# A change to a kernel

A Trainium2 kernel in Tile. Each change is traced through the code before it is run; then its result is given, and at the end why.

## The inputs

From the reference program:

~~~python
kernel_name = 'mk_hybrid_d1_jaxref_r4_895a68'
~~~

The reference program's inputs, by name, type and shape:

~~~text
L0_attn_a_x: float32 [2, 2048, 256]
L0_attn_a_wq: float32 [256, 256]
L0_attn_a_wk: float32 [256, 256]
L0_attn_a_wv: float32 [256, 256]
L0_attn_a_wo: float32 [256, 256]
L0_attn_b_Wqk: float32 [256, 512]
L0_attn_b_bqk: float32 [512]
L0_attn_b_Wgate: float32 [256, 16]
L0_attn_b_bgate: float32 [16]
L0_attn_b_Wproj: float32 [256, 256]
L0_attn_b_bproj: float32 [256]
L0_ffn_gate_w: float32 [8, 256]
L0_ffn_w1: float32 [8, 256, 256]
L0_ffn_w2: float32 [8, 256, 256]
~~~

## The kernel

This version passes the check below. Parts that the changes do not touch are left out, as marked.

~~~python
from contextlib import ExitStack
import concourse.bass as bass
import concourse.tile as tile
from concourse import mybir
from concourse._compat import with_exitstack
F32 = mybir.dt.float32
I32 = mybir.dt.int32
BF16 = mybir.dt.bfloat16
AF = mybir.ActivationFunctionType
ALU = mybir.AluOpType
AX = mybir.AxisListType
PSUM = bass.MemoryType.PSUM
DRAM = bass.MemoryType.DRAM
P = 128
# ... lines 15 to 17 left out
GT = 4
# ... lines 19 to 35 left out
NW = 4
# ... lines 37 to 98 left out
def hybrid_kernel(ctx: ExitStack, tc: tile.TileContext, x, wq, wk, wv, wo, wqk, bqk, wgate, bgate, wproj, bproj,
# ... lines 100 to 104 left out
    def constants(pool, place, dtype, queue):
        o, n = at[place]
        t = pool.tile([P, n], dtype, name=f"cst_{place}")
        queue.dma_start(out=t, in_=consts[:, o : o + n])
# ... lines 109 to 112 left out
    def weight(src, name, cols, queue, pool=cpool):
        t = pool.tile([P, NC, cols], F32, name=name)
        queue.dma_start(out=t, in_=src.rearrange("(c p) n -> p c n", p=P))
# ... lines 116 to 148 left out
        for to, n in ((0, C4), (C4, P - C4)):
# ... lines 150 to 195 left out
    def call(of, g, name, *args):
        if g in of:
            getattr(of[g], name)(*args)
# ... lines 199 to 202 left out
    def linear_attention(route):
        with ExitStack() as st:
            one = st.enter_context(tc.tile_pool(name="la_one", bufs=1))
# ... lines 206 to 220 left out
            class Group:
                def __init__(self, g):
                    self.g, self.begun = g, {}
# ... lines 224 to 242 left out
                def feature(self, dst, of):
                    r, e = self.begun.pop(of)
                    nc.vector.scalar_tensor_tensor(dst, e, 1.0, r, ALU.min, ALU.add)
                def keys(self, hf):
# ... lines 247 to 250 left out
                    self.begun["k"] = self.project(wk_sb, hf)
# ... lines 252 to 256 left out
                def queries(self, hf):
                    if hf == 0:
                        self.qT = pool.tile([P, 2, GW], F32, name="qT", tag="qT", bufs=1)
                    self.begun["q"] = self.project(wq_sb, hf)
# ... lines 261 to 310 left out
            class Tile:
# ... lines 312 to 335 left out
                def values(self):
                    own, tok = groups[self.g], self.tok
                    v_ps = mm.tile([P, D], F32, name="v_ps", tag="mm")
                    for c in range(NC):
                        nc.tensor.matmul(v_ps, own.xnT[:, c, tok], wv_sb[:, c, :], start=(c == 0), stop=(c == NC - 1))
                    self.vm = vm = vms[(self.g * GT + self.i) % 3]
                    for par in range(2):
                        to = vm[:, par * D : par * D + D].rearrange("p (q s e) -> p q s e", s=2, e=HD)
                        nc.scalar.copy(to[:, :, par, :],
                                       v_ps.rearrange("p (q s e) -> p q s e", s=2, e=HD)[:, :, par, :])
                    k_ps = mm.tile([P, NC, P], F32, name="kt_ps", tag="mm")
                    for hf in range(2):
                        nc.tensor.transpose(k_ps[:, hf, :], own.kT[:, hf, tok], ident)
                    self.kt = pool.tile([P, NC, P], F32, name="k_tok", tag="k_tok")
                    nc.scalar.copy(self.kt, k_ps)
# ... lines 351 to 389 left out
            def slot(g, i, now, last):
                coming, behind, past = g + 1, g + 2, g - 1
                if now:
                    now.scores()
                if i == 1:
                    call(groups, coming, "key_sums", 1)
                elif i == 2:
                    call(groups, coming, "products", 1)
                elif i == 3:
                    call(groups, coming, "divide")
                if now:
                    now.masks()
                    now.values()
# ... lines 403 to 409 left out
                elif i == 1:
                    call(routes, past - 1, "pairs")
                elif i == 2:
                    call(routes, past - 1, "ranks")
                elif g < NG - 1:
# ... lines 415 to 422 left out
                elif i == 1:
                    call(routes, past, "normalize", range(GT))
                    call(groups, coming, "queries", 0)
                elif i == 2:
                    call(routes, past, "transposes", "ACT")
                    call(groups, coming, "normalizers")
                elif g < NG - 1:
# ... lines 430 to 437 left out
                elif g == NG - 1 and i == 3:
# ... lines 439 to 445 left out
                elif i == 1:
# ... lines 447 to 449 left out
                elif i == 2:
# ... lines 451 to 455 left out
            with tc.manual_schedule(engines=ORDERED):
                warm(mm, zeros, 5)
                own, then = (groups.setdefault(g, Group(g)) for g in range(2))
# ... lines 459 to 470 left out
                then.norm.scale()
# ... lines 472 to 474 left out
                then.normalize(range(GT))
                then.transposes()
# ... lines 477 to 480 left out
                for g in range(NG):
                    for i in range(GT):
                        now = Tile(g, i)
                        slot(g, i, now, last)
                        last = now
# ... lines 486 to 580 left out
    def experts(acc, name, rows, score):
        with ExitStack() as st:
            pool = st.enter_context(tc.tile_pool(name=f"mx_{name}", bufs=2))
            one = st.enter_context(tc.tile_pool(name=f"mo_{name}", bufs=1))
# ... lines 585 to 670 left out
            slot = one.tile([P, 2 * P], I32, name="slot")
            nc.vector.tensor_scalar_add(slot, s_ps.rearrange("p h t -> p (h t)"), -1.0)
            parts_i = one.tile([P, 2, 2 * P], I32, name="parts_i")
            nc.vector.tensor_scalar(parts_i[:, 0, :], slot, 2, None, ALU.arith_shift_right)
            nc.vector.tensor_scalar(parts_i[:, 1, :], slot, GT - 1, None, ALU.bitwise_and)
# ... lines 676 to 784 left out
                            tc.declare_no_dep(add.ins, other.ins, reason="rows of one expert's slots differ")
                        for other in added:
                            tc.add_manual_dep(add.ins, other.ins.name, landed, reason="sums of the expert before")
                        follow(add, reads[-1:])
                        adds.append(add)
                added = adds
                gather((2, 3, 3, 3, 3, 3, 1, 0)[e])
            return added
    def windowed_attention(src, added, route):
        src_t = src[0:N, :].rearrange("(g n p) d -> g p n d", p=P, n=GT)
        with ExitStack() as st:
            one = st.enter_context(tc.tile_pool(name="wa_one", bufs=1))
            pool = st.enter_context(tc.tile_pool(name="wa", bufs=2))
            kpool = st.enter_context(tc.tile_pool(name="wa_k", bufs=2))
            mm = st.enter_context(tc.tile_pool(name="wa_mm", bufs=4, space=PSUM))
            sc = st.enter_context(tc.tile_pool(name="wa_sc", bufs=1, space=PSUM))
            vms = []
            for n in range(3):
                vm = one.tile([P, GT, 2, H4 // 2, 2, HD], F32, name=f"wvm{n}")
                nc.gpsimd.memset(vm, 0.0)
                vms.append(vm)
            cbs = []
            for n in range(2):
                cb = one.tile([P, P], F32, name=f"cb{n}")
                nc.gpsimd.memset(cb[:, 0:R4], 1.0)
                cbs.append(cb)
            bq = one.tile([P, 2], F32, name="bq")
            nc.vector.tensor_scalar(bq, con("parity_q"), bf_sb[:, 0:1], None, ALU.mult)
            class Group:
                def __init__(self, g):
                    self.g, self.first = g, g % BG == 0
                    self.past = groups.get(g - 1)
                def begin(self):
                    self.norm = Norm(pool, xg[self.g])
                def normalize(self, on_scalar=()):
                    self.xn = pool.tile([P, GT, XR], F32, name="wa_xn", tag="xn", bufs=1)
                    self.norm.apply_scalar(self.xn, on_scalar)
                    for i in range(GT):
                        if i not in on_scalar:
                            self.norm.apply(self.xn, i)
                def add_bias(self):
                    nc.gpsimd.tensor_tensor(xg[self.g], xg[self.g], bproj_sb.unsqueeze(1).to_broadcast([P, GT, D]),
                                            ALU.add)
                def transposes(self, copies="ACT"):
                    self.xnT = transposed(pool, mm, self.xn, copies)
                    self.tk = kpool.tile([P, GT, TOK], F32, name="tk", tag="tk")
                    self.own = self.tk[:, :, D4 + C4 : D4 + D]
                def by_token(self, i):
                    ps = mm.tile([P, TOK], F32, name="tk_ps", tag="mm")
                    for c in range(NC):
                        nc.tensor.matmul(ps, self.xnT[:, c, i * P : (i + 1) * P], wt_sb[:, c, :],
                                         start=(c == 0), stop=(c == NC - 1))
                    nc.vector.tensor_tensor(self.tk[:, i, :], ps, bt_sb, ALU.add)
                def by_channel(self, m):
                    ps = mm.tile([P, GW], F32, name="wqk_ps", tag="mm")
                    for c in range(NC):
                        nc.tensor.matmul(ps, wf_sb[:, c, m, :], self.xnT[:, c, :], start=(c == 0), stop=(c == NC - 1))
                    if m == 0:
                        self.qm = pool.tile([P, 2, GW], F32, name="wqm", tag="wqm")
                        for par in range(2):
                            o = at["parity_q"][0] + par
                            nc.scalar.activation(self.qm[:, par, :], ps, AF.Identity, bias=bq[:, par : par + 1],
                                                 scale=cst[:, o : o + 1])
                    else:
                        nc.scalar.activation(self.kT[:, PAD : PAD + GW], ps, AF.Identity, bias=bf_sb[:, 1:2])
                def keys_before(self):
                    self.kT = kpool.tile([P, PAD + GW], F32, name="wkT", tag="wkT")
                    if self.first:
                        nc.gpsimd.memset(self.kT[:, 0:PAD], 0.0)
                    else:
                        nc.gpsimd.tensor_copy(self.kT[:, 0:PAD], self.past.kT[:, GW : GW + PAD])
                def shifts(self, a=0, z=GT, third=nc.sync):
                    own, past = self.own, self.past
                    if a == 0:
                        self.ks = kpool.tile([P, GT, NW - 1, D4], F32, name="ks", tag="ks")
                        if self.first:
                            nc.gpsimd.memset(self.ks[0:32, 0], 0.0)
                    ks = self.ks
                    for w in range(1, NW):
                        queue = third if w == NW - 1 else nc.sync
# ... lines 865 to 871 stand in the diff
                    tk = self.tk
                    vm = vms[self.g % 3]
                    pairs = tk[:, :, D4 : D4 + C4].rearrange("p i (q s e) -> p i q s e", s=2, e=HD)
                    for par in range(2):
                        nc.gpsimd.tensor_copy(vm[:, :, par, :, par, :], pairs[:, :, :, par, :])
                    self.vb = vb = kpool.tile([P, GT, 2, H4 // 2, 2, HD], F32, name="wvb", tag="wvb")
                    nc.sync.dma_start(out=vb[64:P], in_=vm[0:64])
                    nc.sync.dma_start(out=vb[0:64, 1:GT], in_=vm[64:P, 0 : GT - 1])
                    if self.first:
                        nc.gpsimd.memset(vb[0:64, 0], 0.0)
                    else:
                        nc.sync.dma_start(out=vb[0:64, 0], in_=vms[(self.g - 1) % 3][64:P, GT - 1])
                def gates_begin(self, a=0, z=GT):
                    if a == 0:
                        self.gl = pool.tile([P, GT, H], F32, name="gl", tag="gl")
                    gl, n = self.gl[:, a:z], z - a
                    gm = pool.tile([P, GT], F32, name="gm", tag="gm")[:, a:z]
                    logits = self.tk[:, a:z, D4 + D : TOK]
                    nc.vector.reduce_max(gm, logits, axis=AX.X)
                    nc.vector.tensor_tensor(gl, logits, gm.unsqueeze(2).to_broadcast([P, n, H]), ALU.subtract)
                    nc.scalar.activation(gl, gl, AF.Exp)
                def gates_end(self, a=0, z=GT):
                    gl, n = self.gl[:, a:z], z - a
                    gs = pool.tile([P, GT], F32, name="gs", tag="gs")[:, a:z]
                    nc.vector.reduce_sum(gs, gl, axis=AX.X)
                    nc.vector.reciprocal(gs, gs)
                    nc.vector.tensor_tensor(gl, gl, gs.unsqueeze(2).to_broadcast([P, n, H]), ALU.mult)
                def multiply(self, i, engine=nc.gpsimd):
                    if i == 0:
                        self.s4 = pool.tile([P, GT, NW, NH4], F32, name="s4", tag="s4")
                        self.prs = {}
                    self.prs[i] = pr = pool.tile([P, NW, D4], F32, name="pr4", tag="pr4", bufs=4)
                    q = self.tk[:, i, 0:D4]
                    engine.tensor_tensor(pr[:, 0, :], q, self.own[:, i, :], ALU.mult)
                    engine.tensor_tensor(pr[:, 1:NW, :], q.unsqueeze(1).to_broadcast([P, NW - 1, D4]), self.ks[:, i],
                                         ALU.mult)
                def sum_scores(self, i):
                    nc.vector.reduce_sum(self.s4[:, i].rearrange("p w h -> p (w h)"),
                                         self.prs[i].rearrange("p w (h d) -> p (w h) d", d=HD), axis=AX.X)
                def softmax_begin(self, a=0, z=GT):
                    s4, n = self.s4[:, a:z], z - a
                    if a == 0:
                        if self.first:
                            s4e = s4[:, 0, 1:NW, :].rearrange("p w h -> p (w h)")
                            nc.vector.tensor_tensor(s4e, s4e, con("shift"), ALU.add)
                        self.m4 = pool.tile([P, GT, NH4], F32, name="m4", tag="m4")
                    m4 = self.m4[:, a:z]
                    nc.vector.reduce_max(m4, s4.rearrange("p i w h -> p i h w"), axis=AX.X)
                    nc.vector.tensor_tensor(s4, s4, m4.unsqueeze(2).to_broadcast([P, n, NW, NH4]), ALU.subtract)
                    nc.scalar.activation(s4, s4, AF.Exp, scale=0.25)
                def softmax_end(self, a=0, z=GT):
                    s4, m4, n = self.s4[:, a:z], self.m4[:, a:z], z - a
                    nc.vector.reduce_sum(m4, s4.rearrange("p i w h -> p i h w"), axis=AX.X)
                    nc.vector.reciprocal(m4, m4)
                    nc.vector.tensor_tensor(m4, m4, self.gl[:, a:z, H4:H], ALU.mult)
                    nc.vector.tensor_tensor(s4, s4, m4.unsqueeze(2).to_broadcast([P, n, NW, NH4]), ALU.mult)
                    if a == 0:
                        self.og = pool.tile([P, GT, D4], F32, name="og", tag="og")
                        self.pvs = {}
                def weigh_values(self, i, engine=nc.gpsimd):
                    s4 = self.s4
                    self.pvs[i] = pv = pool.tile([P, D4, NW], F32, name="pv4", tag="pr4", bufs=4)
                    engine.tensor_tensor(pv[:, :, 0].rearrange("p (h d) -> p h d", d=HD),
                                         s4[:, i, 0, :].unsqueeze(2).to_broadcast([P, NH4, HD]),
                                         self.own[:, i, :].rearrange("p (h d) -> p h d", d=HD), ALU.mult)
                    engine.tensor_tensor(
                        pv[:, :, 1:NW].rearrange("p (h d) w -> p w h d", d=HD),
                        s4[:, i, 1:NW, :].unsqueeze(3).to_broadcast([P, NW - 1, NH4, HD]),
                        self.ks[:, i].rearrange("p w (h d) -> p w h d", d=HD), ALU.mult)
                def sum_values(self, i):
                    nc.vector.reduce_sum(self.og[:, i, :], self.pvs[i], axis=AX.X)
            class Tile:
                def __init__(self, g, i):
                    self.g, self.i, self.t = g, i, (g % BG) * GT + i
                    self.pts = {}
                def scores(self):
                    i, t = self.i, self.t
                    kT, qm = groups[self.g].kT, groups[self.g].qm
                    tok = slice(i * P, (i + 1) * P)
                    k0 = PAD + i * P
# ... lines 952 to 1014 left out
                    c_ps = mm.tile([P, 2, P], F32, name="c_ps", tag="mm")
                    nc.tensor.transpose(c_ps[:, 0, :], og[:, self.i, 0:P], ident)
                    nc.tensor.transpose(c_ps[:, 1, :], self.cb, ident)
                    self.cT = pool.tile([P, 2, P], F32, name="cT", tag="cT")
                    nc.scalar.copy(self.cT, c_ps)
                def values(self):
                    g, i, t, pts = self.g, self.i, self.t, self.pts
                    vb = groups[g].vb
                    def va(back):
                        n = g * GT + i - back
                        return vms[n // GT % 3][:, n % GT]
                    o_ps = mm.tile([P, P], F32, name="wo_ps", tag="mm")
                    nc.tensor.transpose(o_ps[0:R4, :], groups[g].og[:, i, P:D4], ident)
                    def weigh(pair, par, v, p, q, start):
                        nc.tensor.matmul(o_ps[R4 + 32 * pair : R4 + 32 * pair + 32, q],
                                         v[:, par, pair].rearrange("p s e -> p (s e)"), p, start=start, stop=True,
                                         skip_group_check=True)
                    everyone = slice(0, P)
                    far = [(0, 2 - n, pts[0][:, n, :]) for n in range(3) if t >= 2 - n]
                    far += [(1, 1 - n, pts[1][:, n, :]) for n in range(2) if t >= 1 - n]
                    near = [(par, half) for par in range(2) for half in range(2)]
                    for k in range(5):
                        if k < len(far):
                            par, back, p = far[k]
                            weigh(0, par, va(back), p, everyone, k == 0)
                        if k < 4:
                            par, half = near[k]
                            q = slice(64 * half, 64 * half + 64)
                            for pair, pt in ((1, pts[1][:, 2 + par, q]), (2, pts[2][:, par, q])):
                                weigh(pair, par, va(0) if half else vb[:, i], pt, q, k == 0)
                    nc.vector.tensor_tensor(self.cT[:, 1, :], o_ps, self.cT[:, 1, :], ALU.mult)
                def project(self):
                    y_ps = mm.tile([P, D], F32, name="pj_ps", tag="mm")
                    for c in range(NC):
                        nc.tensor.matmul(y_ps, self.cT[:, c, :], wproj_sb[:, c, :], start=(c == 0), stop=(c == NC - 1))
                    x = xg[self.g][:, self.i, :]
                    nc.vector.tensor_tensor(x, y_ps, x, ALU.add)
            groups, routes = {}, {}
            tails = []
            end = {}
            def finished(g, i):
                if g < NG - 1:
                    if i == 0:
                        routes[g] = route(g, mm)
                    routes[g].norm.measure(i)
                    done = routes[g] if i == GT - 1 else None
                else:
                    if i == 0:
                        end["xr"] = pool.tile([P, GT, XR], F32, name="xr_end", tag="xn", bufs=1)
                    if i % 2 == 0:
                        tails.append(route(g, mm, i, 2, end["xr"]))
                    tails[-1].norm.measure(i % 2)
                    done = tails[-1] if i % 2 else None
                if done:
                    done.store()
                    done.norm.scale()
            def slot(g, i, now, last, more=None):
                coming, behind, past = g + 1, g + 2, g - 1
                if last:
                    last.transpose(0)
                    last.transpose(1)
                    last.coefficients()
                    if last.g or last.i:
                        call(groups, last.g, "sum_values", last.i)
                begun = g == i == 0
                if i == 0 and g:
                    call(groups, g, "softmax_begin")
                if not begun:
                    now.scores()
                if last:
                    last.transpose(2)
                    last.others()
                if not begun:
                    now.maxima()
                    now.exponentials((2, 3))
                if i == 0:
                    call(groups, coming, "keys_before")
                    if g:
                        call(groups, g, "softmax_end")
                    if coming + 1 < NG:
# ... lines 1095 to 1102 stand in the diff
                    if behind in groups:
                        groups[behind].norm.scale()
                    call(routes, past - 1, "ranks")
                else:
                    call(groups, behind, "normalize")
# ... lines 1108 to 1115 stand in the diff
                    call(groups, coming, "by_channel", i - 2)
                if not begun:
                    now.exponentials((4, 5, 1, 0))
                if last:
                    last.values()
                if i < 2:
                    call(groups, coming, "by_token", 2 * i + 1)
                if i == 0:
                    call(routes, past - 1, "probabilities")
                elif i == 1:
                    call(routes, past, "normalize", range(GT))
                    call(groups, coming, "shifts")
                    call(groups, coming, "values")
                    call(groups, behind, "begin")
                    measure(groups, behind, 0, 1)
                elif i == 2:
                    call(routes, past, "transposes")
                    call(groups, coming, "gates_end")
                    for n in range(GT):
                        call(groups, coming, "multiply", n)
                else:
                    call(routes, past, "logits")
                    call(groups, coming, "sum_scores", 2)
                    call(groups, coming, "sum_scores", 3)
                if last:
                    last.project()
                    finished(last.g, last.i)
                if g == NG - 1 and i == 2:
                    routes[past].logits()
                if i == 0:
                    call(routes, past - 1, "normalized")
                elif i == 3:
                    call(groups, behind, "transposes")
            for g in range(NG):
                for n in ([slice(i, i + 1) for i in range(GT)] if g == 0 else [slice(0, GT)]):
                    load = nc.sync.dma_start(out=xg[g][:, n, :], in_=src_t[g, :, n, :])
                    for add in added:
                        tc.add_manual_dep(load.ins, add.ins.name, landed, reason="sums of the last expert")
            with tc.manual_schedule(engines=ORDERED):
                ready = one.tile([P, 1], F32, name="ready")
                nc.scalar.activation(ready, zeros[:, 0:1], AF.Exp)
                for g in range(2):
                    groups[g] = Group(g)
                    groups[g].begin()
                own, then = groups[0], groups[1]
                measure(groups, 0, *range(GT))
                own.norm.scale()
                warm(mm, xg[0][:, 0, :], 6)
                own.normalize((1, 3))
                own.add_bias()
                measure(groups, 1, 0, 1)
                own.transposes(None)
                own.keys_before()
                measure(groups, 1, 2, 3)
# ... lines 1170 to 1213 stand in the diff
                last.transpose(1)
                last.coefficients()
                own.sum_values(last.i)
                last.transpose(2)
                now.scores()
                last.others()
                now.maxima()
                now.exponentials((2, 3))
                before.probabilities()
                own.sum_values(now.i)
                now.exponentials((4, 5, 1, 0))
                last.values()
                now.transpose(2, nc.vector)
                now.transpose(1, nc.vector)
                last.project()
                now.transpose(0)
                now.coefficients()
                now.others()
                finished(last.g, last.i)
                tails[0].normalize()
                before.normalized()
                now.values()
                before.pairs()
                now.project()
                tails[0].transposes("ACT")
                tails[0].logits()
                finished(now.g, now.i)
                before.ranks()
                tails[0].probabilities()
                tails[1].normalize()
                tails[1].transposes()
                tails[0].normalized()
                tails[0].pairs(nc.vector)
                tails[1].logits()
                tails[1].probabilities()
                tails[0].ranks()
                tails[1].normalized()
                tails[1].pairs(nc.vector)
                tails[1].ranks()
    mid = dpool.tile([NROW, D], F32, name="mid")
    with ExitStack() as st:
        route, rows, score = router(st, mid, "a")
        linear_attention(route)
        added = experts(mid, "a", rows, score)
    with ExitStack() as st:
        route, rows, score = router(st, out, "b")
        windowed_attention(mid, added, route)
        experts(out, "b", rows, score)
def kernel(**inputs):
    import numpy as np
    import concourse.bacc as bacc
    from concourse.bass_utils import run_bass_kernel_spmd
    src = {k: np.asarray(v) for k, v in inputs.items()}
    a = "L0_attn_a_"
    b = "L0_attn_b_"
    consts, at = _constants()
    given = {
        "x": src[a + "x"], "wq": src[a + "wq"], "wk": src[a + "wk"], "wv": src[a + "wv"], "wo": src[a + "wo"],
        "wqk": src[b + "Wqk"], "bqk": src[b + "bqk"], "wgate": src[b + "Wgate"], "bgate": src[b + "bgate"],
        "wproj": src[b + "Wproj"], "bproj": src[b + "bproj"],
        "gate_wt": src["L0_ffn_gate_w"].T, "w1t": src["L0_ffn_w1"].transpose(0, 2, 1),
        "w2t": src["L0_ffn_w2"].transpose(0, 2, 1), "consts": consts,
    }
    nc = bacc.Bacc("TRN2", target_bir_lowering=False, num_devices=1)
    arrays, args = {}, []
    for name, v in given.items():
        v = np.ascontiguousarray(v)
        arrays[f"in_{name}"] = v
        args.append(nc.dram_tensor(f"in_{name}", v.shape, mybir.dt.from_np(v.dtype), kind="ExternalInput").ap())
    out = nc.dram_tensor("out_rows", (NROW, D), F32, kind="ExternalOutput").ap()
    with tile.TileContext(nc) as tc:
        hybrid_kernel(tc, *args, out, at)
    r = run_bass_kernel_spmd(nc, [arrays], core_ids=[0])
    return r.results[0]["out_rows"][0:N].reshape(B, S, D)
~~~

## The check

Each version is built for the chip and then run in the instruction-level simulator with its race detector on. The run must end, and the outputs must be finite and agree with the reference within bounds. A version can fail by a data race, a semaphore race, a deadlock, NaN or inf, wrong values, a read of memory that it has not written, or a refusal by the build. The simulator fills memory that was never written with NaN and refuses most reads of bytes that still belong to an earlier tile. Tile gives a tile its slot at its first write; tiles of one tag take their slots in the order in which the code first writes them, while other ready work may be reordered; a deadlock over slots is found when the kernel is built.

## Change 1, to the kernel above

~~~diff
--- before.py
+++ after.py
@@ -865,7 +865,8 @@
                         queue.dma_start(out=ks[w : w + ROWS, a:z, w - 1, :], in_=own[0:ROWS, a:z])
                         queue.dma_start(out=ks[w + ROWS : P, a:z, w - 1, :], in_=own[ROWS : P - w, a:z])
                         b = max(a, 1)
-                        queue.dma_start(out=ks[0:w, b:z, w - 1, :], in_=own[P - w : P, b - 1 : z - 1])
+                        if b < z:
+                            queue.dma_start(out=ks[0:w, b:z, w - 1, :], in_=own[P - w : P, b - 1 : z - 1])
                         if a == 0 and not self.first:
                             queue.dma_start(out=ks[0:w, 0, w - 1, :], in_=past.own[P - w : P, GT - 1, :])
                 def values(self):
@@ -1095,8 +1096,6 @@
                         groups[behind] = Group(behind)
                 elif i == 1:
                     call(routes, past - 1, "pairs")
-                    if more:
-                        more()
                 elif i == 2:
                     call(groups, coming, "gates_begin")
                     measure(groups, behind, 2, 3)
@@ -1108,8 +1107,11 @@
                     call(groups, behind, "add_bias")
                     call(groups, coming, "sum_scores", 0)
                     call(groups, coming, "sum_scores", 1)
-                for n in (() if begun else (0, 1), (2,), (3,), ())[i]:
-                    call(groups, g, "weigh_values", n)
+                if more:
+                    more(i)
+                else:
+                    for n in ((0, 1), (2,), (3,), ())[i]:
+                        call(groups, g, "weigh_values", n)
                 if i < 2:
                     call(groups, coming, "by_token", 2 * i)
                 else:
@@ -1170,44 +1172,51 @@
                 then.norm.scale()
                 for i in range(2):
                     own.by_token(i)
-                own.shifts(0, 2, nc.gpsimd)
-                for m in range(2):
-                    own.by_channel(m)
+                    own.shifts(i, i + 1, nc.gpsimd)
+                own.gates_begin(0, 2)
+                own.by_channel(0)
+                own.gates_end(0, 2)
+                own.by_channel(1)
+                own.multiply(0, nc.vector)
                 own.by_token(2)
+                own.sum_scores(0)
                 first = Tile(0, 0)
                 first.scores()
+                own.softmax_begin(0, 1)
                 then.normalize(range(GT))
+                own.softmax_end(0, 1)
                 own.by_token(3)
+                own.values()
                 own.shifts(2, GT, nc.gpsimd)
                 then.transposes()
                 first.maxima()
                 first.exponentials((2, 3, 4, 5, 1, 0))
-                own.gates_begin(0, 2)
-                own.values()
-                then.add_bias()
-                own.gates_end(0, 2)
-                for i in range(2):
-                    own.multiply(i, nc.vector)
-                    own.sum_scores(i)
-                own.softmax_begin(0, 2)
-                own.gates_begin(2, GT)
-                own.multiply(2, nc.vector)
-                own.softmax_end(0, 2)
                 own.weigh_values(0, nc.vector)
                 own.sum_values(0)
-                def other_half():
-                    own.sum_scores(2)
-                    own.gates_end(2, GT)
-                    own.multiply(3, nc.vector)
-                    own.sum_scores(3)
-                    own.softmax_begin(2, GT)
-                    own.weigh_values(1, nc.vector)
-                    own.softmax_end(2, GT)
+                own.multiply(1, nc.vector)
+                own.sum_scores(1)
+                def other_tiles(i):
+                    if i == 1:
+                        own.softmax_begin(1, 2)
+                        own.gates_begin(2, GT)
+                        own.multiply(2, nc.vector)
+                        own.softmax_end(1, 2)
+                        own.weigh_values(1, nc.vector)
+                        own.sum_scores(2)
+                    elif i == 2:
+                        own.gates_end(2, GT)
+                        own.multiply(3, nc.vector)
+                        own.sum_scores(3)
+                        own.softmax_begin(2, GT)
+                        then.add_bias()
+                        own.softmax_end(2, GT)
+                        own.weigh_values(2)
+                        own.weigh_values(3)
                 last = None
                 for g in range(NG):
                     for i in range(GT - 1 if g == NG - 1 else GT):
                         now = Tile(g, i) if g or i else first
-                        slot(g, i, now, last, other_half if (g, i) == (0, 1) else None)
+                        slot(g, i, now, last, None if g else other_tiles)
                         last = now
                 now, before, own = Tile(NG - 1, GT - 1), routes[NG - 2], groups[NG - 1]
                 last.transpose(0)
~~~

### Trace

1. Hunk by hunk.
 - `shifts`: the wrap DMA into `ks[0:w, b:z]` becomes conditional on `b < z`.
 - `slot`, i == 1: the call of `more()` goes away.
 - `slot`, weigh block: `more(i)` replaces the block when given, otherwise `(0, 1), (2,), (3,), ()` runs. It touches tag `pr4` (bufs 4), `s4`, `m4`, `gl`.
 - Prologue: shifts per tile, gates and softmax in ranges 0:1, 1:2, 2:4, `values` before `shifts(2, GT)`, and `then.add_bias` moved to slot (0,2). It touches `ks`, `tk`, `gl`, `gm`, `gs`, `s4`, `m4`, `og`, `xg[1]`.
 - Loop: `None if g else other_tiles` passes the closure in all four slots of group 0.

2. Does `ks` stay fully written? `shifts(0, 1)`: a = 0 allocates `ks` and memsets `ks[0:32, 0]`. For w = 1..3 the two DMAs write rows w to P of column 0. b = 1 = z, so the wrap is skipped, and the empty slice never forms. `shifts(1, 2)`: no new tile; rows w to P of column 1, then b = 1 < 2 copies `own[P - w : P, 0:1]` into `ks[0:w, 1:2]`. `shifts(2, GT)`: b = 2, columns 2 and 3 take their wrap from 1 and 2. Rows 0:w of column 0 are zero by `nc.gpsimd.memset(self.ks[0:32, 0], 0.0)`. The memset overlaps later DMAs, and Tile orders that write-write pair. Each source column exists: `by_token(i)` precedes `shifts(i, i + 1)`, and `by_token(2)` and `(3)` precede the last. For the other groups a = 0, z = 4, so the new test is true.

3. Gates. `gates_begin(0, 2)` reads logits of `tk` columns 0 and 1, both added before. It creates `gl`; `gates_begin(2, GT)` in slot (0,1) only slices it, after `by_token(3)`. `gates_end(0, 2)` precedes `softmax_end(0, 1)` and `(1, 2)`; `gates_end(2, GT)` precedes `softmax_end(2, GT)`. Columns 0:2 and 2:4 are each exponentiated and divided once. Group 1's `gates_begin` falls at the head of i == 2, between the halves of group 0, but writes its own `gl`, the second of two buffers; a third comes only in slot (1,2).

4. Does any softmax range read a score not yet summed, or skip one? Tile 0: `multiply(0)` creates `s4` and `prs`, `sum_scores(0)`, `softmax_begin(0, 1)` with the first-group shift on `s4[:, 0]`, then `softmax_end(0, 1)`, which creates `og` and `pvs`. Tile 1: `multiply(1)`, `sum_scores(1)` in the prologue, `softmax_begin(1, 2)` in slot (0,1); a = 1, so neither the shift nor `m4` is repeated. Tiles 2 and 3: `sum_scores(2)` at the end of `more(1)`, `sum_scores(3)` in `more(2)`, both ahead of `softmax_begin(2, GT)`. The one-column slices keep their rank, so the rearranges and broadcasts hold. In slot (0,0) `if i == 0 and g` is false, so group 0 is never normalized a second time.

5. Are values weighed before they are summed? Tile 0: `weigh_values(0)`, `sum_values(0)` in the prologue, and the guard `if last.g or last.i` skips a repeat. Tile 1: weighed in `more(1)`, summed at the head of slot (0,2). Tile 2: weighed in `more(2)`, summed at the head of slot (0,3). Tile 3: weighed in `more(2)`, summed at the head of slot (1,0). `og` columns are therefore produced ahead of the PE transposes in `others` and `values`.

6. Tag `pr4`, four buffers, vector and gpsimd in fixed order. First writes: pr0, pv0, pr1, pr2, pv1, pr3, pv2, pv3, then group 1's pr0 to pr3. pv1 is the fifth; pr0 and pv0 were already read by earlier vector instructions. pr3 follows `sum_scores(2)`. pv2 and pv3 are on gpsimd, with readers of pr0, pv0, pr1, pr2 all earlier on vector. At group 1's pr0 only pv2 and pv3 remain unread once `sum_values(1)` and `sum_scores(3)` have run, so two buffers are free.

7. Does group 1's pr3 close a cycle? By strict rotation it would take pv3's buffer, read in slot (1,0), while `sum_scores(3)` of group 1 stands in slot (0,3), earlier on vector. That would be a deadlock.

8. Correction to that rotation. The allocator takes from a pool of free buffers. pr2 can follow `sum_values(2)` at the head of slot (0,3), and pr3 can take pr0's buffer after `sum_scores(0)` of group 1 in the same slot, ahead of `sum_scores(3)`. The unchanged later groups meet exactly this sequence: pv3 weighed in slot (g,2), summed in (g+1,0), with four multiplies in between. Strict rotation would stop them too, so that model is contradicted by the printed steady loop, and group 0 adds no further live tile.

9. Cross-engine waits in the prologue. Vector: adds 0 and 1, gate maximum and subtraction, then a wait for scalar `Exp`. That `Exp` is issued ahead of both `by_channel` activations, so it needs no later vector work. `multiply(0)` waits for the `ks` DMAs, which need column 0 of `tk` and the memset only. The add of `by_token(2)` is behind `multiply(0)`, so its `mm` buffer is held longer, but neither the DMAs nor `multiply(0)` need that PE result. `softmax_end(0, 1)` waits for an `Exp` behind the `by_channel` activations, whose PE work is earlier. The PE sequence is unchanged: by_token 0, 1, by_channel 0, 1, by_token 2, scores, by_token 3, transposes. The bodies of `maxima` and `exponentials` are left out, but their place after `then.transposes()` stays.

10. `own.values()` now precedes `shifts(2, GT)`. It reads `tk[:, :, D4 : D4 + C4]` after all four token adds, and writes `vms[0]` and `wvb`. The shifts only read `tk`, so no operand conflicts; Tile supplies the waits for the vb DMAs.

11. `then.add_bias()` now lies in slot (0,2). It rewrites `xg[1]` after `then.normalize(range(GT))`, whose input must be without bias, so the move only lengthens a write-after-read gap. The residual of group 1 is first touched in slot (1,1), by `last.project()` of tile (1,0). The slot's own `add_bias` calls serve `behind`, groups 2 and up, so group 1 gets the bias once.

12. Closure and operands. `other_tiles` looks up `own` and `then` late, yet `own` is rebound only after the loops, at `now, before, own = ...`. `more(0)` and `more(3)` do nothing; all four weighings of group 0 are accounted for. Every moved gpsimd operation works on SBUF tiles, and the Trainium skill page "PSUM — Partial Sum Buffer" bars gpsimd only from PSUM. No tile is enlarged.

13. Weighing. No fault is found. The riskiest access is gpsimd `own.weigh_values(3)` taking a `pr4` buffer just before group 1's multiplies; `sum_scores` 0 of `coming` in slot (0,3) frees the one that pr3 needs. Some risk remains in the left-out bodies under fixed engine order. The forecast is a pass.

Verdict before the run: it passes the check (chance of passing: 87 in 100).

### Result

The version passed the check. It also gave the right result on a Trainium2 chip.

## Why change 1 passed

A near version read memory that it had not written, or went out of bounds:

~~~text
RuntimeError: Attempt to read data for sbuf tensor tk_4857 (id: 794) accessed memory that's potentially conflicting with
  - qm_2619 (line 285, id: 431)
  - qm_3022 (line 285, id: 494)
~~~

From that version to this one:

~~~diff
--- before.py
+++ after.py
@@ -1175,5 +1175,4 @@
                     own.shifts(i, i + 1, nc.gpsimd)
                 own.gates_begin(0, 2)
-                own.values()
                 own.by_channel(0)
                 own.gates_end(0, 2)
@@ -1188,4 +1187,5 @@
                 own.softmax_end(0, 1)
                 own.by_token(3)
+                own.values()
                 own.shifts(2, GT, nc.gpsimd)
                 then.transposes()
~~~

The fragile move is `own.values()`, which now runs before `own.shifts(2, GT, nc.gpsimd)`. It takes `pairs = tk[:, :, D4 : D4 + C4]` over all four tile columns, and gpsimd copies these into `vm`. Column i of `tk` gets its bytes only from `nc.vector.tensor_tensor(self.tk[:, i, :], ps, bt_sb, ALU.add)` in `by_token(i)`. The printed order has `own.by_token(2)` and `own.by_token(3)` ahead of `own.values()`, so all four columns are written first.

The near version called `own.values()` right after `own.gates_begin(0, 2)`, when only `by_token(0)` and `by_token(1)` had been issued. Columns 2 and 3 then had no earlier writer for Tile to order the copy behind. The message names `tk_4857` as the tile read and `qm_2619` and `qm_3022` as owners of the conflicting bytes. The message names no instruction, but `values` is the only call that differs, and its only read of `tk` is the gpsimd copy. Moving that one line below `own.by_token(3)` removed the fault.

The deciding rule comes from the code and the message: a copy through `[:, :]` needs every column written first, and the simulator refuses most reads of bytes that still belong to an earlier tile. The `shifts` and `gates_begin` calls left earlier take explicit ranges that match the columns already written.

The trace in hindsight. Step 10 decided it: `values` reads `tk` "after all four token adds". Step 13 ranked `own.weigh_values(3)` as the riskiest access, while the near run broke at the read of `tk`; the reason that mattered was still on the page.

Step 1 is false in "gates and softmax in ranges 0:1, 1:2, 2:4": the gates run in 0:2 and 2:4, and only the softmax uses those three ranges.

Step 7 raised a deadlock under strict rotation of the four `pr4` buffers, and step 8 rejected that model from the printed steady loop. The build and run confirm that no slot deadlock arises. Step 9 rested partly on the left-out bodies of `maxima` and `exponentials`, and step 11 on the left-out `Norm`; the pass settles them for the simulator, and the chip run separately gave the right result.

To carry over. When a call is moved earlier among per-tile writers, check the range it reads: a whole-tile slice such as `tk[:, :, ...]` must stay after the writer of the last column, even where ranged calls beside it may go earlier.
